# A change to a kernel

A Trainium2 kernel in raw Bass. Each change is traced through the code before it is run; then its result is given, and at the end why.

## The inputs

The reference program's inputs, by name, type and shape:

~~~text
x: float32 [64, 128, 128]
adj: float32 [128, 128]
L0_gnn_Wg0: float32 [128, 128]
L0_gnn_bg0: float32 [128]
L0_gnn_Wg1: float32 [128, 128]
L0_gnn_bg1: float32 [128]
L0_gnn_Wih: float32 [4, 512, 128]
L0_gnn_Whh: float32 [4, 512, 128]
L0_gnn_bih: float32 [4, 512]
L0_gnn_bhh: float32 [4, 512]
L1_gnn_W: float32 [128, 128]
L1_gnn_a: float32 [256, 1]
L2_gnn_Wqkv: float32 [128, 384]
L2_gnn_Wo: float32 [128, 128]
L3_gnn_W1: float32 [128, 128]
L3_gnn_b1: float32 [128]
L3_gnn_W2: float32 [128, 128]
L3_gnn_b2: float32 [128]
~~~

## The kernel

This version passes the check below. Parts that the changes do not touch are left out, as marked.

~~~python
from contextlib import ExitStack
import numpy as np
import concourse.bass as bass
from concourse import mybir
F32 = mybir.dt.float32
BF16 = mybir.dt.bfloat16
U32 = mybir.dt.uint32
ALU = mybir.AluOpType
ACT = mybir.ActivationFunctionType
AX = mybir.AxisListType
P = 128
B = 64
D = 128
GB = 4
NG = B // GB
W4 = GB * D
SKIPS = 4
ALPHA = 0.2
NEG = -1e30
EPS = 1e-5
BATCH = {1: 4, 2: 8, 3: 8, 4: 16}
STEPS = P - 2
POINTS = (32, 64, 64)
KB = 16
NB = P // 2 // KB
PACE = (5, 4, 4)
TWIST_PACE = 6
def ds(a, n):
    return slice(a, a + n)
def v4(t, s, f):
    return t[:, 0:s * 2 * f].rearrange("p (s c f) -> p s c f", s=s, c=2)
class Chain:
    def __init__(self, eng, sem, base=0):
        self.eng, self.sem, self.n = eng, sem, base
    def note(self, ins):
        self.n += 1
        ins.then_inc(self.sem, 1)
        return self.n
    def __call__(self, ins):
        self.eng.wait_ge(self.sem, self.note(ins))
STATS_AT = 0
PRE_AT = 6
FINISH_AT = 8
GRAPH_AT = 10
LSTM_AT = GRAPH_AT + 2 * NG + 1
def gates(s):
    return (0, 2, 1, 3) if s else (0, 2, 3)
class Unit:
    def __init__(self, p, it, s, h):
        self.p, self.it, self.s, self.h = p, it, s, h
        self.gb, self.nw = BATCH[p], P // p
        self.n = self.gb * self.nw
        self.b0 = (2 * it + h) * self.gb
# ... lines 54 to 80 left out
UNITS = timetable()
GATES_AT, PRODUCT_AT, FINISH_UNIT_AT = {}, {}, {}
# ... lines 83 to 87 left out
FIRST_MIXER_STEPS = max(STEPS, UNITS[-1].finish_at + 1)
N_GATES = UNITS[-1].k0 + len(gates(UNITS[-1].s))
HALVES = 2 * (NG + 1)
GAT_H, ATT_H = 0, HALVES + 2
N_HALVES = ATT_H + HALVES + 1
SLOTS = [("gat", k) for k in range(-1, NG + 1)] + [("root", 3)] + [("att", k) for k in range(-1, NG + 1)] + [("root", 4)]
def needs(slot):
    kind, k = slot
    if kind == "root":
        return (ATT_H if k == 3 else N_HALVES + 1) - 1
    h0 = GAT_H if kind == "gat" else ATT_H
    return h0 + (2 * k + 2 if k < NG else 2 * NG - 1)
def block_ends():
    ends, h = [], 0
    for ps in range(len(POINTS)):
        for b in range(NB):
            h += sum(1 for s in range(b * KB, (b + 1) * KB) if s % PACE[ps] == PACE[ps] - 1)
            ends.append(h)
        h += 2
    return ends
def slot_of_block(n):
    reach = block_ends()[n] + (0 if n % NB == NB - 1 else 2)
    return max(j for j in range(len(SLOTS)) if needs(SLOTS[j]) <= reach)
HIST_AFTER = max(j for j in range(len(SLOTS)) if needs(SLOTS[j]) <= block_ends()[NB - 1] + 2)
BLOCKS_AFTER = {}
for _n in range(len(POINTS) * NB):
    BLOCKS_AFTER.setdefault(slot_of_block(_n), []).append(_n)
def build(nc, A_, out_d):
    with ExitStack() as ctx:
        sb = lambda n, s, d=F32: ctx.enter_context(nc.sbuf_tensor(n, s, d))
        sem = lambda n: ctx.enter_context(nc.semaphore(n))
        sems = lambda names: [sem(n) for n in names.split()]
        bank = [ctx.enter_context(nc.psum_tensor(f"bank{i}", [P, 512], F32)) for i in range(8)]
        ident, low, upper, sub, ones, iota_f, limit_row = [sb(n, [P, P]) for n in "ident low upper sub ones iota_f limit_row".split()]
        identb = sb("identb", [P, P], BF16)
        half, grid, limit = sb("half", [P, 1]), sb("grid", [P, POINTS[0]]), sb("limit", [P, 1])
        adj, A, A1, Ln = [sb(n, [P, P]) for n in "adj A A1 Ln".split()]
        X3 = [sb(f"X3{i}", [P, 3]) for i in range(2)]
        sa, g2 = sb("sa", [P, 3]), sb("g2", [P, 2])
        V, GAM = sb("V", [P, P]), sb("GAM", [P, P])
        col = {n: sb("col_" + n, [P, 1]) for n in (
            "deg rowsum diag pos inv dinv root p nb den rec wn sg2 c u sgm mxe mxd mnd lo w cnt1 lam mn idx ss inr lmax sign gcol").split()}
        Nm, NT, XT, VT, D_, QT, TT_ = [sb(n, [P, P]) for n in "Nm NT XT VT D_ QT TT_".split()]
        W01, de, ne2p, eneg = sb("W01", [P, 2 * P]), sb("de", [P, 2 * P]), sb("ne2p", [P, P + 1]), sb("eneg", [P, P + 1])
        d2, n2 = sb("d2", [P, P // 2, 2]), sb("n2", [P, P // 2, 2])
# ... lines 133 to 138 left out
        en8, pc, qc, esg = sb("en8", [P, 8]), sb("pc", [P, 7]), sb("qc", [P, 7]), sb("esg", [P, 7])
        X, HT = sb("X", [P, B, D]), sb("HT", [P, B, P])
        adjT, wg0, wg1, w1T, w1, wo, l3w1, l3w2 = [sb(n, [P, P]) for n in "adjT wg0 wg1 w1T w1 wo l3w1 l3w2".split()]
        brow, rs4, bg4 = sb("brow", [1, 3, P]), sb("rs4", [1, GB, P]), sb("bg4", [1, GB, P])
        wih, whh = sb("wih", [P, SKIPS, 4, P]), sb("whh", [P, SKIPS, 4, P])
        bl, bias = sb("bl", [P, 2, SKIPS * 4]), sb("bias", [P, SKIPS * 4])
        avec, wa = sb("avec", [P, 2]), sb("wa", [P, 2])
# ... lines 146 to 150 left out
        T = [[sb(f"T{i}{k}", [P, W4]) for k in range(6)] for i in range(2)]
        sm = [sb(f"sm{i}", [P, 16]) for i in range(2)]
        G = [sb(f"G{i}", [P, 4, 512]) for i in range(2)]
        C = [sb(f"C{i}", [P, 512]) for i in range(2)]
        H = [sb(f"H{i}", [P, 512]) for i in range(2)]
        HTf = HT[:, :, :].rearrange("p b t -> p (b t)")
        DL = [g[:, :, :].rearrange("p a b -> p (a b)") for g in G]
        PB = [HTf[:, ds(2304 * i, 2304)] for i in range(2)]
        prod = HTf[:, ds(4608, 2048)]
        c_adj, x_in, w_in = sems("c_adj x_in w_in")
        out_done = [sem("out_done0"), sem("out_done1")]
        s_pool, s_const, identb_ready = sems("s_pool s_const identb_ready")
        deg_ps, dinv_in, dinv_rt, dinv_rep, ln_r, ln_t = sems("deg_ps dinv_in dinv_rt dinv_rep ln_r ln_t")
        x_ready, oh_ready, s_ready, gx_ready, sa_ready, root_ready, v_ready, vr_ready, p_ready, kk_ready, gam_ready, w_ready, wr_ready = sems(
            "x_ready oh_ready s_ready gx_ready sa_ready root_ready v_ready vr_ready p_ready kk_ready gam_ready w_ready wr_ready")
        td_in, td_rep, wy_ps, wy_sb, wy_v = sems("td_in td_rep wy_ps wy_sb wy_v")
        m_ready, dl_ready, p_done, pr_ready, sgn_ready, sum_ps, hist_in, hist_ps = sems(
            "m_ready dl_ready p_done pr_ready sgn_ready sum_ps hist_in hist_ps")
        lam_rdy, lam_ps, nrm_in, nrm_rt, z_rdy, z_ps, y_rdy, u_ps, u_sb = sems("lam_rdy lam_ps nrm_in nrm_rt z_rdy z_ps y_rdy u_ps u_sb")
        ch_e, ch_r, ch_n = sems("ch_e ch_r ch_n")
        stats_in, rstd_rt, ln_rdy, pre_pe, pre_sb = sems("stats_in rstd_rt ln_rdy pre_pe pre_sb")
        a_h, a_s0, a_u1, a_s1, a_h1, a_s2, a_u2, a_s3, a_out = [sem("a_" + n) for n in "h s0 u1 s1 h1 s2 u2 s3 out".split()]
        l_pe, l_act, l_ig, l_c, l_t, l_h = [sem("l_" + n) for n in "pe act ig c t h".split()]
        st_T, st_x = sem("st_T"), sem("st_x")
        g_h, g_T, g_hT, g_w, g_wh, g_m, g_e, g_PT, g_pT, g_o, g_x = [sem("g_" + n) for n in "h T hT w wh m e PT pT o x".split()]
        q_h, q_T, q_hT, q_g, q_gT, q_s, q_v, q_vs, q_m, q_e, q_PT, q_pT, q_o, q_x = [sem("q_" + n) for n in "h T hT g gT s v vs m e PT pT o x".split()]
        r_h, r_s0, r_a, r_s1, r_hid, r_s2, r_o2, r_s3, r_out = [sem("r_" + n) for n in "h s0 a s1 hid s2 o2 s3 out".split()]
        blk = ctx.enter_context(nc.Block())
        def half4(t):
            return t[:, :].rearrange("p (b d) -> p b d", b=GB)
        def gate_bank(k):
            return bank[2 + k % 6]
        @blk.sync
        def _(e):
            e.dma_start(adj[:, :], A_["adj"]).then_inc(c_adj, 16)
            for k in range(4):
                e.dma_start(X[:, ds(16 * k, 16), :], A_["x"][ds(16 * k, 16)].rearrange("b t d -> t b d")).then_inc(x_in, 16)
            for g in range(NG):
                e.wait_ge(r_out, g + 1)
                e.dma_start(out_d[ds(g * GB, GB)].rearrange("b t d -> t b d"), half4(T[g % 2][5])).then_inc(out_done[g % 2], 16)
            for s in out_done:
                e.wait_ge(s, 16 * NG // 2)
        @blk.gpsimd
        def _(e):
            e.memset(ones[:, :], 1.0).then_inc(s_pool, 1)
            e.memset(half[:, :], 0.5).then_inc(s_pool, 1)
            e.memset(V[:, STEPS:P], 0.0).then_inc(s_pool, 1)
            e.memset(GAM[:, STEPS:P], 0.0).then_inc(s_pool, 1)
            e.iota(iota_f[:, :], pattern=[[1, P]], base=0, channel_multiplier=0, allow_small_or_imprecise_dtypes=True).then_inc(s_pool, 1)
            e.iota(limit[:, :], pattern=[[0, 1]], base=-P, channel_multiplier=2, allow_small_or_imprecise_dtypes=True).then_inc(s_pool, 1)
            e.iota(limit_row[:, :], pattern=[[2, P]], base=-P, channel_multiplier=0, allow_small_or_imprecise_dtypes=True).then_inc(s_pool, 1)
            e.iota(grid[:, :], pattern=[[1, POINTS[0]]], base=0, channel_multiplier=POINTS[0], allow_small_or_imprecise_dtypes=True).then_inc(s_pool, 1)
            e.wait_ge(s_pool, 8)
            for t, op, base, cm, st in ((ident, ALU.is_equal, 0, 1, -1), (low, ALU.is_gt, 0, 1, -1), (upper, ALU.is_gt, 0, -1, 1), (sub, ALU.is_equal, -1, 1, -1)):
                e.affine_select(out=t[:, :], in_=ones[:, :], compare_op=op, fill=0.0, base=base, pattern=[[st, P]], channel_multiplier=cm).then_inc(s_const, 1)
            e.wait_ge(s_const, 4)
            e.tensor_copy(out=identb[:, :], in_=ident[:, :]).then_inc(identb_ready, 1)
            e.tensor_copy(out=X3[0][:, 1:2], in_=ident[:, 1:2]).then_inc(oh_ready, 1)
            e.wait_ge(dinv_in, 1)
            e.tensor_tensor(out=col["root"][:, :], in0=col["inv"][:, :], in1=half[:, :], op=ALU.pow).then_inc(dinv_rt, 1)
            e.wait_ge(dinv_rep, 1)
            for i in range(FIRST_MIXER_STEPS):
                if i < STEPS:
                    e.wait_ge(sa_ready, i + 1)
                    e.tensor_tensor(out=col["root"][:, :], in0=sa[:, 0:1], in1=half[:, :], op=ALU.pow).then_inc(root_ready, 1)
                if i < STEPS - 1:
                    e.wait_ge(gx_ready, i)
                    e.wait_ge(p_ready, i)
                    e.tensor_copy(out=X3[(i + 1) % 2][:, 1:2], in_=ident[:, ds(i + 2, 1)]).then_inc(oh_ready, 1)
                for x in PRODUCT_AT.get(i, []):
                    u, h, n = x.index, x.h, x.n
                    e.wait_ge(l_act, x.k0 + 2)
                    if u >= 2:
                        e.wait_ge(l_h, u - 1)
                    o = T[h][2] if x.s else C[h]
                    e.tensor_tensor(out=o[:, 0:n], in0=G[h][:, 0, 0:n], in1=G[h][:, 2, 0:n], op=ALU.mult).then_inc(l_ig, 1)
            for ps, f in enumerate(POINTS):
                def table(b):
                    n = ps * NB + b
                    if b == 0:
                        e.wait_ge(m_ready, ps + 1)
                    if n >= 2:
                        e.wait_ge(p_done, n - 1)
                    e.tensor_tensor(out=v4(DL[n % 2], KB, f), in0=M[:, 0:f].unsqueeze(1).unsqueeze(1).to_broadcast([P, KB, 2, f]),
                                    in1=d2[:, ds(b * KB, KB), :].unsqueeze(3).to_broadcast([P, KB, 2, f]), op=ALU.subtract).then_inc(dl_ready, 1)
                table(0)
                for b in range(NB):
                    if b < NB - 1:
                        table(b + 1)
                    n = ps * NB + b
                    e.wait_ge(p_done, n + 1)
                    if n:
                        e.wait_ge(sgn_ready, n)
                    pb = v4(PB[n % 2], KB + 2, f)
                    pr = v4(prod, KB, f)
                    if b < NB - 1:
                        e.tensor_tensor(out=pr, in0=pb[:, 1:KB + 1], in1=pb[:, 2:KB + 2], op=ALU.mult).then_inc(pr_ready, 1)
                    else:
                        e.tensor_tensor(out=pr[:, 0:KB - 1], in0=pb[:, 1:KB], in1=pb[:, 2:KB + 1], op=ALU.mult).then_inc(pr_ready, 1)
                        e.tensor_tensor(out=pr[:, KB - 1, 0], in0=pb[:, KB, 0], in1=pb[:, KB + 1, 0], op=ALU.mult).then_inc(pr_ready, 1)
            e.wait_ge(nrm_in, 1)
            e.tensor_tensor(out=col["root"][:, :], in0=col["inr"][:, :], in1=half[:, :], op=ALU.pow).then_inc(nrm_rt, 1)
        @blk.scalar
        def _(e):
# ... lines 255 to 266 left out
            def ln(g, done):
                for b in range(g * GB, (g + 1) * GB):
                    i = e.activation(T[g % 2][0][:, ds(b % GB * D, D)], X[:, b, :], ACT.Relu, bias=nbias[:, b:b + 1], scale=rstd[:, b:b + 1])
                i.then_inc(done, 1)
            def copy(dst, src, done):
                e.copy(out=dst[:, :], in_=src[:, :]).then_inc(done, 1)
            def root(n):
                e.wait_ge(stats_in, n)
                e.activation(rootv[:, :], var[:, :], ACT.Sqrt).then_inc(rstd_rt, 1)
            for i in range(FIRST_MIXER_STEPS):
# ... lines 277 to 281 left out
                if 0 <= g < NG and not odd:
                    e.wait_ge(a_s0, g + 1)
                    copy(T[g % 2][1], bank[2], a_u1)
                elif 0 <= g < NG:
                    if g + 1 < NG:
                        ln(g + 1, a_h)
                    e.wait_ge(a_s2, g + 1)
                    copy(T[g % 2][3], bank[4], a_u2)
                if i in FINISH_UNIT_AT:
# ... lines 291 to 337 left out
            for it in range(NG // 2):
# ... lines 339 to 344 left out
                for g in pair:
                    e.wait_ge(r_s1, g + 1)
                    e.activation(T[g % 2][2][:, :], bank[4 * (g % 2) + 1][:, :], ACT.Relu, bias=l3b1[:, 0:1]).then_inc(r_hid, 1)
        @blk.tensor
        def _(e):
            bc = lambda v: v.to_broadcast([P, P])
            mm = lambda out, l, r, start=True, stop=True: e.matmul(out, l, r, start=start, stop=stop)
            def each(dst, lhs, rhs, start=True):
                for b in range(GB):
                    i = mm(dst[:, ds(b * P, P)], lhs(b), rhs(b), start=start, stop=start or b == GB - 1)
                return i
            def turn(dst, src):
                for b in range(GB):
                    i = e.transpose(dst[:, ds(b * P, P)], src[:, ds(b * P, P)], ident[:, :])
                return i
            part = lambda t: (lambda b: t[:, ds(b * P, P)])
            whole = lambda t: (lambda b: t[:, :])
            e.wait_ge(c_adj, 16)
            e.wait_ge(s_const, 4)
            mm(bank[0][:, 0:1], adj[:, :], ones[:, 0:1]).then_inc(deg_ps, 1)
            e.wait_ge(dinv_rep, 1)
            mm(bank[1][:, 0:P], bc(col["dinv"][:, 0:1]), ident[:, :]).then_inc(dinv_rep, 1)
            e.wait_ge(ln_r, 1)
            e.transpose(bank[0][:, 0:P], Ln[:, :], ident[:, :]).then_inc(ln_t, 1)
            def one_off():
                e.wait_ge(w_in, 16 * 18)
                mm(bank[2][0:1, 0:P], ones[:, 0:1], adjT[:, :]).then_inc(pre_pe, 1)
                mm(bank[3][:, 0:2], w1T[:, :], avec[:, :]).then_inc(pre_pe, 1)
                mm(bank[4][:, 0:P], qkvT[:, 0, :], qkvT[:, 1, :]).then_inc(pre_pe, 1)
                mm(bank[5][:, 0:P], qkvT[:, 2, :], wo[:, :]).then_inc(pre_pe, 1)
                mm(bank[6][:, 0:P], ones[0:1, :], b2r[0:1, :]).then_inc(pre_pe, 1)
            def window(w):
                i, place = divmod(w, 3)
                g, odd = divmod(i - GRAPH_AT, 2)
                if i == PRE_AT and place == 0:
                    one_off()
                if 0 <= g < NG and not odd and place == 0:
                    if g == 0:
                        e.wait_ge(pre_sb, 7)
                    e.wait_ge(a_h, g + 1)
                    each(bank[2], part(T[g % 2][0]), whole(adjT)).then_inc(a_s0, 1)
                if 0 <= g - 1 < NG and not odd and place == 1:
                    g = g - 1
                    e.wait_ge(a_u2, g + 1)
                    e.wait_ge(a_out, g)
                    mm(bank[5][:, :], brow[0:1, 1, :], rs4[0:1, :, :], stop=False)
                    mm(bank[5][:, :], wg1[:, :], T[g % 2][3][:, :], start=False).then_inc(a_s3, 1)
                    g = g + 1
                if 0 <= g < NG and not odd and place == 2:
                    e.wait_ge(a_u1, g + 1)
                    mm(bank[3][:, :], brow[0:1, 2, :], bg4[0:1, :, :], stop=False)
                    each(bank[3], part(T[g % 2][1]), whole(wg0), start=False).then_inc(a_s1, 1)
                if 0 <= g < NG and odd and place == 1:
                    e.wait_ge(a_h1, g + 1)
                    each(bank[4], part(T[g % 2][2]), whole(adjT)).then_inc(a_s2, 1)
                for x, q in GATES_AT.get(w, []):
                    gate, k, n, h = gates(x.s)[q], x.k0 + q, x.n, x.h
                    if k == 0:
                        e.wait_ge(a_out, NG)
                    if q == 0 and x.needs is not None:
                        e.wait_ge(l_h, x.needs + 1)
                    if q == 0 and x.s:
                        e.wait_ge(l_h, x.index - 1)
                    if k >= 6:
                        e.wait_ge(l_act, k - 5)
                    o = gate_bank(k)[:, 0:n]
                    xs = HT[:, ds(x.b0, x.gb), x.s:x.s + (x.nw - 1) * x.p + 1:x.p]
                    i = mm(o.rearrange("p (b w) -> p b w", b=x.gb), wih[:, x.p - 1, gate, :], xs, stop=(x.s == 0))
                    if x.s:
                        i = mm(o, whh[:, x.p - 1, gate, :], H[h][:, 0:n], start=False)
                    i.then_inc(l_pe, 1)
            for i in range(FIRST_MIXER_STEPS):
                if i < STEPS:
                    xi = X3[i % 2]
                    e.wait_ge(x_ready, 2 * i + 2)
                    e.wait_ge(oh_ready, i + 1)
                    mm(bank[0][:, 0:3], bc(xi[:, 0:1]), xi[:, 0:3]).then_inc(s_ready, 1)
                    mm(bank[1][:, 0:2], A[:, :], xi[:, 0:2]).then_inc(gx_ready, 1)
                window(3 * i)
                if i < STEPS:
                    v = V[:, i:i + 1]
                    e.wait_ge(v_ready, i + 1)
                    mm(bank[0][:, ds(P, P)], bc(v), ident[:, :]).then_inc(vr_ready, 1)
                    e.wait_ge(p_ready, i + 1)
                    mm(bank[0][:, 4:5], bc(v), col["p"][:, :]).then_inc(kk_ready, 1)
                window(3 * i + 1)
                if i < STEPS:
                    e.wait_ge(w_ready, i + 1)
                    mm(bank[1][:, ds(P, P)], bc(col["wn"][:, 0:1]), ident[:, :]).then_inc(wr_ready, 1)
                window(3 * i + 2)
            e.wait_ge(l_h, len(UNITS))
            e.wait_ge(td_in, 2)
            mm(bank[3][:, 0:2 * P], ones[:, :], W01[:, :]).then_inc(td_rep, 1)
            mm(bank[0][:, 0:P], V[:, :], V[:, :]).then_inc(wy_ps, 1)
            e.transpose(bank[1][:, 0:P], V[:, :], ident[:, :]).then_inc(wy_ps, 1)
            def residual_turns(k):
                for g in range(3 * k, min(3 * k + 3, NG)):
                    if g >= 4:
                        e.wait_ge(st_x, g - 3)
                    for b in range(GB):
                        t = e.transpose(bank[4 + g % 4][:, ds(b * P, P)], HT[:, g * GB + b, :], ident[:, :])
                    t.then_inc(st_T, 1)
# ... lines 447 to 530 left out
        def _(e):
            c = lambda n: col[n][:, :]
            TT = lambda o, a, b, op: e.tensor_tensor(out=o, in0=a, in1=b, op=op)
            STT = lambda o, a, s, b, o0, o1: e.scalar_tensor_tensor(out=o, in0=a, scalar=s, in1=b, op0=o0, op1=o1)
            TS = lambda o, a, s1, s2, o0, o1=None: e.tensor_scalar(o, a, s1, s2, o0, *([o1] if o1 else []))
            link = Chain(e, ch_e)
            net = Chain(e, ch_n)
            def rows(b):
                return e.bn_stats(out=stat[:, b, :], in_=X[:, b, :])
            def stats_1():
                net(TT(mean[:, :], stat[:, :, 1], stat[:, :, 4], ALU.add))
                net(TT(dm[:, :], stat[:, :, 1], stat[:, :, 4], ALU.subtract))
                net(TT(var[:, :], stat[:, :, 2], stat[:, :, 5], ALU.add))
                net(TS(var[:, :], var[:, :], 1.0 / D, EPS, ALU.mult, ALU.add))
                net(TT(dm[:, :], dm[:, :], dm[:, :], ALU.mult))
                net(STT(var[:, :], dm[:, :], 0.25, var[:, :], ALU.mult, ALU.add))
                e.reciprocal(out=var[:, :], in_=var[:, :]).then_inc(stats_in, 1)
            def stats_2(n):
                e.wait_ge(rstd_rt, n)
                net(e.reciprocal(out=dm[:, :], in_=rootv[:, :]))
                net(TT(dm[:, :], dm[:, :], var[:, :], ALU.mult))
                net(TT(dm[:, :], dm[:, :], rootv[:, :], ALU.add))
                net(TS(rstd[:, :], dm[:, :], 0.5, None, ALU.mult))
                STT(nbias[:, :], mean[:, :], -0.5, rstd[:, :], ALU.mult, ALU.mult).then_inc(ln_rdy, 1)
            def one_off():
                net(TS(gmask[:, :], adj[:, :], 0.0, NEG, ALU.is_equal, ALU.mult))
                net(TS(cmask[:, :], upper[:, :], NEG, None, ALU.mult))
                net(TT(sq[:, :], ones[:, :], upper[:, :], ALU.subtract))
                net(TT(sq[:, :], sq[:, :], adj[:, :], ALU.mult))
                net(TT(cmask[:, :], cmask[:, :], sq[:, :], ALU.add))
                e.wait_ge(w_in, 16 * 18)
                net(TT(bias[:, :], bl[:, 0, :], bl[:, 1, :], ALU.add))
                e.wait_ge(pre_pe, 5)
                e.tensor_copy(out=brow[0:1, 2, :], in_=bank[2][0:1, 0:P]).then_inc(pre_sb, 1)
                e.tensor_copy(out=wa[:, :], in_=bank[3][:, 0:2]).then_inc(pre_sb, 1)
                e.tensor_copy(out=mqk[:, :], in_=bank[4][:, 0:P]).then_inc(pre_sb, 1)
                e.tensor_copy(out=wvo[:, :], in_=bank[5][:, 0:P]).then_inc(pre_sb, 1)
                e.tensor_copy(out=b2rep[:, :], in_=bank[6][:, 0:P]).then_inc(pre_sb, 1)
                e.wait_ge(pre_sb, 5)
                e.tensor_copy(out=rs4[:, :, :], in_=brow[0:1, 2:3, :].to_broadcast([1, GB, P])).then_inc(pre_sb, 1)
                e.tensor_copy(out=bg4[:, :, :], in_=brow[0:1, 0:1, :].to_broadcast([1, GB, P])).then_inc(pre_sb, 1)
            def first_mixer(i, place):
                g, odd = divmod(i - GRAPH_AT, 2)
                j = i - STATS_AT
                if place == 0 and 0 <= j < 8:
                    e.wait_ge(x_in, 64)
                    for b in range(8 * j, 8 * j + 8):
                        r = rows(b)
                    net(r)
                if place == 0 and i == PRE_AT + 1:
                    one_off()
                if place == 0 and i == FINISH_AT:
                    stats_1()
                if place == 2 and i == FINISH_AT:
                    stats_2(1)
                if place == 0 and odd and 0 <= g < NG:
                    e.wait_ge(a_s1, g + 1)
                    TS(T[g % 2][2][:, :], bank[3][:, :], 0.0, None, ALU.max).then_inc(a_h1, 1)
                if place == 2 and not odd and 0 <= g - 1 < NG:
                    e.wait_ge(a_s3, g)
                    TS(HT[:, ds((g - 1) * GB, GB), :].rearrange("p b d -> p (b d)"), bank[5][:, :], 0.0, None, ALU.max).then_inc(a_out, 1)
                if i in FINISH_UNIT_AT:
                    x = FINISH_UNIT_AT[i]
                    u, h, n = x.index, x.h, x.n
                    if place == 0 and x.s:
                        e.wait_ge(l_act, x.k0 + 3)
                        net(TT(C[h][:, 0:n], G[h][:, 1, 0:n], C[h][:, 0:n], ALU.mult))
                    if place == 1 and x.s:
                        e.wait_ge(l_ig, u + 1)
                        TT(C[h][:, 0:n], C[h][:, 0:n], T[h][2][:, 0:n], ALU.add).then_inc(l_c, 1)
                    if place == 2:
                        e.wait_ge(l_t, u + 1)
                        v3 = lambda a: a.rearrange("p (b w) -> p b w", b=x.gb)
                        o = v3(H[h][:, 0:n]) if x.s < x.p - 1 else HT[:, ds(x.b0, x.gb), x.p - 1:x.p - 1 + (x.nw - 1) * x.p + 1:x.p]
                        TT(o, v3(G[h][:, 3, 0:n]), v3(T[h][3][:, 0:n]), ALU.mult).then_inc(l_h, 1)
            def residual(g):
                e.wait_ge(st_T, g + 1)
                xg = X[:, ds(g * GB, GB), :]
                TT(xg, half4(bank[4 + g % 4]), xg, ALU.add).then_inc(st_x, 1)
                e.wait_ge(st_x, g + 1)
                for b in range(g * GB, (g + 1) * GB):
                    r = rows(b)
                net(r)
# ... lines 614 to 626 left out
            def gat_scores(g):
                t, bk, m = T[g % 2], bank[3 * (g % 2):], sm[g % 2]
                e.wait_ge(g_w, g + 1)
                net(e.tensor_copy(out=m[:, 0:GB], in_=bk[0][:, 0:GB]))
                for b in range(GB):
                    i = STT(t[3][:, ds(b * P, P)], bk[2][:, ds(b * P, P)], m[:, b:b + 1], gmask[:, :], ALU.add, ALU.add)
                net(i)
                net(STT(t[3][:, :], t[3][:, :], ALPHA, t[3][:, :], ALU.mult, ALU.max))
                e.tensor_reduce(out=m[:, 4:8], in_=half4(t[3]), axis=AX.X, op=ALU.max, negate=True).then_inc(g_m, 1)
            def att_scores(g):
                t, bk, m = T[g % 2], bank[3 * (g % 2):], sm[g % 2]
                e.wait_ge(q_v, g + 1)
                e.tensor_copy(out=H[g % 2][:, :], in_=bk[0][:, :]).then_inc(q_vs, 1)
                e.wait_ge(q_s, g + 1)
                net(STT(half4(t[3]), half4(bk[2]), float(D) ** -0.5, cmask[:, :].unsqueeze(1).to_broadcast([P, GB, P]), ALU.mult, ALU.add))
                e.tensor_reduce(out=m[:, 4:8], in_=half4(t[3]), axis=AX.X, op=ALU.max, negate=True).then_inc(q_m, 1)
# ... lines 643 to 666 left out
            link(e.tensor_tensor_reduce(out=A1[:, :], in0=adj[:, :], in1=ident[:, :], scale=1.0, scalar=0.0, op0=ALU.mult, op1=ALU.add, accum_out=c("diag")))
# ... lines 668 to 671 left out
            link(TS(c("inv"), c("deg"), 1e-30, None, ALU.max))
            e.reciprocal(out=c("inv"), in_=c("inv")).then_inc(dinv_in, 1)
            e.wait_ge(dinv_rt, 1)
            TT(c("dinv"), c("root"), c("pos"), ALU.mult).then_inc(dinv_rep, 1)
            e.wait_ge(dinv_rep, 2)
            link(STT(A1[:, :], ident[:, :], c("deg"), adj[:, :], ALU.mult, ALU.subtract))
            STT(Ln[:, :], A1[:, :], c("dinv"), bank[1][:, 0:P], ALU.mult, ALU.mult).then_inc(ln_r, 1)
            e.wait_ge(ln_t, 1)
            e.wait_ge(ln_r, 1)
            link(TT(A1[:, :], bank[0][:, 0:P], Ln[:, :], ALU.add))
            link(TS(A[:, :], A1[:, :], 0.5, None, ALU.mult))
            for i in range(FIRST_MIXER_STEPS):
                hh = i < STEPS
                if hh:
                    xi, v, gam = X3[i % 2], V[:, i:i + 1], GAM[:, i:i + 1]
                    TT(xi[:, 0:1], A[:, i:i + 1], low[:, i:i + 1], ALU.mult).then_inc(x_ready, 1)
                    TT(xi[:, 2:3], A[:, i:i + 1], low[:, i + 1:i + 2], ALU.mult).then_inc(x_ready, 1)
                first_mixer(i, 0)
                if hh:
                    e.wait_ge(s_ready, i + 1)
                    e.tensor_copy(out=sa[:, :], in_=bank[0][:, 0:3]).then_inc(sa_ready, 1)
                    e.wait_ge(sa_ready, i + 1)
                    link(TS(c("sg2"), sa[:, 1:2], 0.0, 2.0, ALU.is_ge, ALU.mult))
                    e.wait_ge(gx_ready, i + 1)
                    link(e.tensor_copy(out=g2[:, :], in_=bank[1][:, 0:2]))
                first_mixer(i, 1)
                if hh:
                    e.wait_ge(root_ready, i + 1)
                    link(STT(c("nb"), c("sg2"), 1.0, c("root"), ALU.subtract, ALU.mult))
                    STT(v, xi[:, 1:2], c("nb"), xi[:, 0:1], ALU.mult, ALU.add).then_inc(v_ready, 1)
                    STT(c("p"), g2[:, 1:2], c("nb"), g2[:, 0:1], ALU.mult, ALU.add).then_inc(p_ready, 1)
                    link(STT(c("den"), sa[:, 1:2], c("nb"), sa[:, 0:1], ALU.mult, ALU.add))
                    link(TS(c("den"), c("den"), 1e-30, None, ALU.max))
                    link(e.reciprocal(out=c("rec"), in_=c("den")))
                    STT(gam, sa[:, 2:3], 0.0, c("rec"), ALU.is_gt, ALU.mult).then_inc(gam_ready, 1)
                    e.wait_ge(kk_ready, i + 1)
                    e.wait_ge(gam_ready, i + 1)
                    link(TS(c("c"), bank[0][:, 4:5], gam, -0.5, ALU.mult, ALU.mult))
                    link(STT(c("u"), v, c("c"), c("p"), ALU.mult, ALU.add))
                    TS(c("wn"), c("u"), gam, -1.0, ALU.mult, ALU.mult).then_inc(w_ready, 1)
                    e.wait_ge(w_ready, i + 1)
                    e.wait_ge(vr_ready, i + 1)
                    link(STT(A1[:, :], bank[0][:, ds(P, P)], c("wn"), A[:, :], ALU.mult, ALU.add))
                first_mixer(i, 2)
                if hh:
                    e.wait_ge(wr_ready, i + 1)
                    link(STT(A[:, :], bank[1][:, ds(P, P)], v, A1[:, :], ALU.mult, ALU.add))
            TT(W01[:, 0:P], A[:, :], ident[:, :], ALU.mult).then_inc(td_in, 1)
            TT(W01[:, P:2 * P], A[:, :], sub[:, :], ALU.mult).then_inc(td_in, 1)
            e.wait_ge(td_rep, 1)
# ... lines 722 to 754 left out
            link(e.tensor_reduce(out=c("mxe"), in_=ee, axis=AX.X, op=ALU.max, apply_absolute_value=True))
            link(e.tensor_reduce(out=c("mxd"), in_=d, axis=AX.X, op=ALU.max))
            link(e.tensor_reduce(out=c("mnd"), in_=d, axis=AX.X, op=ALU.min))
# ... lines 758 to 761 left out
            link(e.tensor_scalar(c("sgm").bitcast(U32), c("w").bitcast(U32), 0x7f800000, 0x7f000000, ALU.bitwise_and, ALU.bitwise_xor))
# ... lines 763 to 828 left out
                    link(e.tensor_copy(out=c("cnt1"), in_=bank[6][:, 0:1]))
                else:
                    link(TS(red[:, 0:f], cnt[:, 0:f], limit[:, :], None, ALU.is_le))
                    link(e.tensor_reduce(out=c("cnt1"), in_=red[:, 0:f], axis=AX.X, op=ALU.add))
# ... lines 833 to 858 left out
            link(e.tensor_reduce(out=c("mn"), in_=gq[:, :], axis=AX.X, op=ALU.min))
            link(TS(msk[:, :], gq[:, :], c("mn"), None, ALU.is_le))
            link(STT(msk[:, :], msk[:, :], -1000.0, iota_f[:, :], ALU.mult, ALU.add))
            link(e.tensor_reduce(out=c("idx"), in_=msk[:, :], axis=AX.X, op=ALU.min))
# ... lines 863 to 870 left out
            link(e.tensor_tensor_reduce(out=sq[:, :], in0=zb[:, :], in1=zb[:, :], scale=1.0, scalar=0.0, op0=ALU.mult, op1=ALU.add, accum_out=c("ss")))
# ... lines 872 to 878 left out
            link(e.tensor_reduce(out=c("lmax"), in_=bank[6][:, 0:P], axis=AX.X, op=ALU.max, apply_absolute_value=True))
# ... lines 880 to 923 left out
def kernel(x, adj, L0_gnn_Wg0, L0_gnn_bg0, L0_gnn_Wg1, L0_gnn_bg1, L0_gnn_Wih, L0_gnn_Whh, L0_gnn_bih, L0_gnn_bhh,
# ... lines 925 to 939 left out
    A_ = {n: nc.dram_tensor(f"in_{n}", a.shape, F32, kind="ExternalInput").ap() for n, a in arrays.items()}
    out_d = nc.dram_tensor("out_x", (B, P, D), F32, kind="ExternalOutput").ap()
# ... lines 942 to 945 left out
~~~

## The check

Each version is built for the chip and then run in the instruction-level simulator with its race detector on. The run must end, and the outputs must be finite and agree with the reference within bounds. A version can fail by a data race, a semaphore race, a deadlock, NaN or inf, wrong values, a read of memory that it has not written, or a refusal by the build. The simulator fills memory that was never written with NaN and refuses most reads of bytes that still belong to an earlier tile. The race detector takes semaphore waits and drains, with what follows from them, as order. Queue order serves between TensorE's matmuls and transposes, except in the row-tile case below; on another engine it does not order a compute instruction's write after an earlier compute instruction's read, whatever the distance. It also counts as data races, when nothing orders them, two engines on one PSUM bank and 32-partition quadrant, reads included; two matmuls from different row tiles of one tiling mode into one bank and quadrant; and two Pool instructions in which different Q7 cores both read or both write the same 16 partitions, the cores being counted from each operand's start partition. A wait on an engine's compute instruction covers its earlier compute instructions. Most reads of SBUF or PSUM bytes last written under another tensor's name are refused, padding included.

## Change 1, to the kernel above

~~~diff
--- before.py
+++ after.py
@@ -123,10 +123,11 @@
         half, grid, limit = sb("half", [P, 1]), sb("grid", [P, POINTS[0]]), sb("limit", [P, 1])
         adj, A, A1, Ln = [sb(n, [P, P]) for n in "adj A A1 Ln".split()]
         X3 = [sb(f"X3{i}", [P, 3]) for i in range(2)]
+        vm, xm, xc = sb("vm", [P, 2]), sb("xm", [P, 2]), sb("xc", [P, 1])
         sa, g2 = sb("sa", [P, 3]), sb("g2", [P, 2])
         V, GAM = sb("V", [P, P]), sb("GAM", [P, P])
         col = {n: sb("col_" + n, [P, 1]) for n in (
-            "deg rowsum diag pos inv dinv root p nb den rec wn sg2 c u sgm mxe mxd mnd lo w cnt1 lam mn idx ss inr lmax sign gcol").split()}
+            "deg rowsum diag pos inv dinv root p nb den rec wn sg2 s0 c gv gp sgm mxe mxd mnd lo w cnt1 lam mn idx ss inr lmax sign gcol").split()}
         Nm, NT, XT, VT, D_, QT, TT_ = [sb(n, [P, P]) for n in "Nm NT XT VT D_ QT TT_".split()]
         W01, de, ne2p, eneg = sb("W01", [P, 2 * P]), sb("de", [P, 2 * P]), sb("ne2p", [P, P + 1]), sb("eneg", [P, P + 1])
         d2, n2 = sb("d2", [P, P // 2, 2]), sb("n2", [P, P // 2, 2])
@@ -139,7 +140,7 @@
         en8, pc, qc, esg = sb("en8", [P, 8]), sb("pc", [P, 7]), sb("qc", [P, 7]), sb("esg", [P, 7])
         X, HT = sb("X", [P, B, D]), sb("HT", [P, B, P])
         adjT, wg0, wg1, w1T, w1, wo, l3w1, l3w2 = [sb(n, [P, P]) for n in "adjT wg0 wg1 w1T w1 wo l3w1 l3w2".split()]
-        brow, rs4, bg4 = sb("brow", [1, 3, P]), sb("rs4", [1, GB, P]), sb("bg4", [1, GB, P])
+        brow, bias0, bias1 = sb("brow", [1, 3, P]), sb("bias0", [P, P]), sb("bias1", [P, P])
         wih, whh = sb("wih", [P, SKIPS, 4, P]), sb("whh", [P, SKIPS, 4, P])
         bl, bias = sb("bl", [P, 2, SKIPS * 4]), sb("bias", [P, SKIPS * 4])
         avec, wa = sb("avec", [P, 2]), sb("wa", [P, 2])
@@ -157,19 +158,20 @@
         DL = [g[:, :, :].rearrange("p a b -> p (a b)") for g in G]
         PB = [HTf[:, ds(2304 * i, 2304)] for i in range(2)]
         prod = HTf[:, ds(4608, 2048)]
-        c_adj, x_in, w_in = sems("c_adj x_in w_in")
+        c_adj, w_in = sems("c_adj w_in")
+        x_in = [sem(f"x_in{k}") for k in range(4)]
         out_done = [sem("out_done0"), sem("out_done1")]
         s_pool, s_const, identb_ready = sems("s_pool s_const identb_ready")
         deg_ps, dinv_in, dinv_rt, dinv_rep, ln_r, ln_t = sems("deg_ps dinv_in dinv_rt dinv_rep ln_r ln_t")
-        x_ready, oh_ready, s_ready, gx_ready, sa_ready, root_ready, v_ready, vr_ready, p_ready, kk_ready, gam_ready, w_ready, wr_ready = sems(
-            "x_ready oh_ready s_ready gx_ready sa_ready root_ready v_ready vr_ready p_ready kk_ready gam_ready w_ready wr_ready")
+        x_ready, a_ready, oh_ready, s_ready, gx_ready, sa_ready, root_ready, v_ready, vr_ready, p_ready, kk_ready, gam_ready, w_ready, wr_ready = sems(
+            "x_ready a_ready oh_ready s_ready gx_ready sa_ready root_ready v_ready vr_ready p_ready kk_ready gam_ready w_ready wr_ready")
         td_in, td_rep, wy_ps, wy_sb, wy_v = sems("td_in td_rep wy_ps wy_sb wy_v")
         m_ready, dl_ready, p_done, pr_ready, sgn_ready, sum_ps, hist_in, hist_ps = sems(
             "m_ready dl_ready p_done pr_ready sgn_ready sum_ps hist_in hist_ps")
         lam_rdy, lam_ps, nrm_in, nrm_rt, z_rdy, z_ps, y_rdy, u_ps, u_sb = sems("lam_rdy lam_ps nrm_in nrm_rt z_rdy z_ps y_rdy u_ps u_sb")
         ch_e, ch_r, ch_n = sems("ch_e ch_r ch_n")
         stats_in, rstd_rt, ln_rdy, pre_pe, pre_sb = sems("stats_in rstd_rt ln_rdy pre_pe pre_sb")
-        a_h, a_s0, a_u1, a_s1, a_h1, a_s2, a_u2, a_s3, a_out = [sem("a_" + n) for n in "h s0 u1 s1 h1 s2 u2 s3 out".split()]
+        a_h, a_s0, a_u1, a_s1, a_b0, a_h1, a_s2, a_u2, a_s3, a_b1, a_out = [sem("a_" + n) for n in "h s0 u1 s1 b0 h1 s2 u2 s3 b1 out".split()]
         l_pe, l_act, l_ig, l_c, l_t, l_h = [sem("l_" + n) for n in "pe act ig c t h".split()]
         st_T, st_x = sem("st_T"), sem("st_x")
         g_h, g_T, g_hT, g_w, g_wh, g_m, g_e, g_PT, g_pT, g_o, g_x = [sem("g_" + n) for n in "h T hT w wh m e PT pT o x".split()]
@@ -184,7 +186,7 @@
         def _(e):
             e.dma_start(adj[:, :], A_["adj"]).then_inc(c_adj, 16)
             for k in range(4):
-                e.dma_start(X[:, ds(16 * k, 16), :], A_["x"][ds(16 * k, 16)].rearrange("b t d -> t b d")).then_inc(x_in, 16)
+                e.dma_start(X[:, ds(16 * k, 16), :], A_["x"][ds(16 * k, 16)].rearrange("b t d -> t b d")).then_inc(x_in[k], 16)
             for g in range(NG):
                 e.wait_ge(r_out, g + 1)
                 e.dma_start(out_d[ds(g * GB, GB)].rearrange("b t d -> t b d"), half4(T[g % 2][5])).then_inc(out_done[g % 2], 16)
@@ -205,7 +207,7 @@
                 e.affine_select(out=t[:, :], in_=ones[:, :], compare_op=op, fill=0.0, base=base, pattern=[[st, P]], channel_multiplier=cm).then_inc(s_const, 1)
             e.wait_ge(s_const, 4)
             e.tensor_copy(out=identb[:, :], in_=ident[:, :]).then_inc(identb_ready, 1)
-            e.tensor_copy(out=X3[0][:, 1:2], in_=ident[:, 1:2]).then_inc(oh_ready, 1)
+            e.tensor_copy(out=X3[0][:, 2:3], in_=ident[:, 1:2]).then_inc(oh_ready, 1)
             e.wait_ge(dinv_in, 1)
             e.tensor_tensor(out=col["root"][:, :], in0=col["inv"][:, :], in1=half[:, :], op=ALU.pow).then_inc(dinv_rt, 1)
             e.wait_ge(dinv_rep, 1)
@@ -216,7 +218,7 @@
                 if i < STEPS - 1:
                     e.wait_ge(gx_ready, i)
                     e.wait_ge(p_ready, i)
-                    e.tensor_copy(out=X3[(i + 1) % 2][:, 1:2], in_=ident[:, ds(i + 2, 1)]).then_inc(oh_ready, 1)
+                    e.tensor_copy(out=X3[(i + 1) % 2][:, 2:3], in_=ident[:, ds(i + 2, 1)]).then_inc(oh_ready, 1)
                 for x in PRODUCT_AT.get(i, []):
                     u, h, n = x.index, x.h, x.n
                     e.wait_ge(l_act, x.k0 + 2)
@@ -282,7 +284,12 @@
                 if 0 <= g < NG and not odd:
                     e.wait_ge(a_s0, g + 1)
                     copy(T[g % 2][1], bank[2], a_u1)
-                elif 0 <= g < NG:
+                if 1 <= g <= NG and not odd:
+                    e.wait_ge(a_b1, g)
+                    e.activation(HT[:, ds((g - 1) * GB, GB), :].rearrange("p b d -> p (b d)"), T[(g - 1) % 2][4][:, :], ACT.Relu).then_inc(a_out, 1)
+                if 0 <= g < NG and odd:
+                    e.wait_ge(a_b0, g + 1)
+                    e.activation(T[g % 2][2][:, :], T[g % 2][5][:, :], ACT.Relu).then_inc(a_h1, 1)
                     if g + 1 < NG:
                         ln(g + 1, a_h)
                     e.wait_ge(a_s2, g + 1)
@@ -349,9 +356,9 @@
         def _(e):
             bc = lambda v: v.to_broadcast([P, P])
             mm = lambda out, l, r, start=True, stop=True: e.matmul(out, l, r, start=start, stop=stop)
-            def each(dst, lhs, rhs, start=True):
+            def each(dst, lhs, rhs):
                 for b in range(GB):
-                    i = mm(dst[:, ds(b * P, P)], lhs(b), rhs(b), start=start, stop=start or b == GB - 1)
+                    i = mm(dst[:, ds(b * P, P)], lhs(b), rhs(b))
                 return i
             def turn(dst, src):
                 for b in range(GB):
@@ -373,30 +380,33 @@
                 mm(bank[4][:, 0:P], qkvT[:, 0, :], qkvT[:, 1, :]).then_inc(pre_pe, 1)
                 mm(bank[5][:, 0:P], qkvT[:, 2, :], wo[:, :]).then_inc(pre_pe, 1)
                 mm(bank[6][:, 0:P], ones[0:1, :], b2r[0:1, :]).then_inc(pre_pe, 1)
+            def one_off_biases():
+                e.wait_ge(pre_sb, 5)
+                mm(bank[3][:, ds(P, P)], brow[0:1, 2, :], brow[0:1, 0, :]).then_inc(pre_pe, 1)
+                mm(bank[4][:, ds(P, P)], brow[0:1, 1, :], brow[0:1, 2, :]).then_inc(pre_pe, 1)
             def window(w):
                 i, place = divmod(w, 3)
                 g, odd = divmod(i - GRAPH_AT, 2)
                 if i == PRE_AT and place == 0:
                     one_off()
-                if 0 <= g < NG and not odd and place == 0:
+                if i == PRE_AT + 2 and place == 0:
+                    one_off_biases()
+                if not 0 <= g < NG:
+                    pass
+                elif not odd and place == 0:
                     if g == 0:
                         e.wait_ge(pre_sb, 7)
                     e.wait_ge(a_h, g + 1)
                     each(bank[2], part(T[g % 2][0]), whole(adjT)).then_inc(a_s0, 1)
-                if 0 <= g - 1 < NG and not odd and place == 1:
-                    g = g - 1
-                    e.wait_ge(a_u2, g + 1)
-                    e.wait_ge(a_out, g)
-                    mm(bank[5][:, :], brow[0:1, 1, :], rs4[0:1, :, :], stop=False)
-                    mm(bank[5][:, :], wg1[:, :], T[g % 2][3][:, :], start=False).then_inc(a_s3, 1)
-                    g = g + 1
-                if 0 <= g < NG and not odd and place == 2:
+                elif not odd and place == 2:
                     e.wait_ge(a_u1, g + 1)
-                    mm(bank[3][:, :], brow[0:1, 2, :], bg4[0:1, :, :], stop=False)
-                    each(bank[3], part(T[g % 2][1]), whole(wg0), start=False).then_inc(a_s1, 1)
-                if 0 <= g < NG and odd and place == 1:
+                    each(bank[3], part(T[g % 2][1]), whole(wg0)).then_inc(a_s1, 1)
+                elif odd and place == 1:
                     e.wait_ge(a_h1, g + 1)
                     each(bank[4], part(T[g % 2][2]), whole(adjT)).then_inc(a_s2, 1)
+                elif odd and place == 2:
+                    e.wait_ge(a_u2, g + 1)
+                    mm(bank[5][:, :], wg1[:, :], T[g % 2][3][:, :]).then_inc(a_s3, 1)
                 for x, q in GATES_AT.get(w, []):
                     gate, k, n, h = gates(x.s)[q], x.k0 + q, x.n, x.h
                     if k == 0:
@@ -416,17 +426,18 @@
             for i in range(FIRST_MIXER_STEPS):
                 if i < STEPS:
                     xi = X3[i % 2]
-                    e.wait_ge(x_ready, 2 * i + 2)
+                    e.wait_ge(x_ready, i + 1)
                     e.wait_ge(oh_ready, i + 1)
                     mm(bank[0][:, 0:3], bc(xi[:, 0:1]), xi[:, 0:3]).then_inc(s_ready, 1)
-                    mm(bank[1][:, 0:2], A[:, :], xi[:, 0:2]).then_inc(gx_ready, 1)
+                    e.wait_ge(a_ready, i + 1)
+                    mm(bank[1][:, 0:2], A[:, :], xi[:, 0:3:2]).then_inc(gx_ready, 1)
                 window(3 * i)
                 if i < STEPS:
                     v = V[:, i:i + 1]
                     e.wait_ge(v_ready, i + 1)
+                    e.wait_ge(p_ready, i + 1)
+                    mm(bank[1][:, 4:5], bc(v), col["p"][:, :]).then_inc(kk_ready, 1)
                     mm(bank[0][:, ds(P, P)], bc(v), ident[:, :]).then_inc(vr_ready, 1)
-                    e.wait_ge(p_ready, i + 1)
-                    mm(bank[0][:, 4:5], bc(v), col["p"][:, :]).then_inc(kk_ready, 1)
                 window(3 * i + 1)
                 if i < STEPS:
                     e.wait_ge(w_ready, i + 1)
@@ -566,29 +577,32 @@
                 e.tensor_copy(out=mqk[:, :], in_=bank[4][:, 0:P]).then_inc(pre_sb, 1)
                 e.tensor_copy(out=wvo[:, :], in_=bank[5][:, 0:P]).then_inc(pre_sb, 1)
                 e.tensor_copy(out=b2rep[:, :], in_=bank[6][:, 0:P]).then_inc(pre_sb, 1)
-                e.wait_ge(pre_sb, 5)
-                e.tensor_copy(out=rs4[:, :, :], in_=brow[0:1, 2:3, :].to_broadcast([1, GB, P])).then_inc(pre_sb, 1)
-                e.tensor_copy(out=bg4[:, :, :], in_=brow[0:1, 0:1, :].to_broadcast([1, GB, P])).then_inc(pre_sb, 1)
+            def one_off_biases():
+                e.wait_ge(pre_pe, 7)
+                e.tensor_copy(out=bias0[:, :], in_=bank[3][:, ds(P, P)]).then_inc(pre_sb, 1)
+                e.tensor_copy(out=bias1[:, :], in_=bank[4][:, ds(P, P)]).then_inc(pre_sb, 1)
             def first_mixer(i, place):
                 g, odd = divmod(i - GRAPH_AT, 2)
                 j = i - STATS_AT
-                if place == 0 and 0 <= j < 8:
-                    e.wait_ge(x_in, 64)
-                    for b in range(8 * j, 8 * j + 8):
+                if 0 <= j < 8:
+                    e.wait_ge(x_in[j // 2], 16)
+                    for b in range(8 * j + (0, 4, 6)[place], 8 * j + (4, 6, 8)[place]):
                         r = rows(b)
                     net(r)
                 if place == 0 and i == PRE_AT + 1:
                     one_off()
+                if place == 0 and i == PRE_AT + 3:
+                    one_off_biases()
                 if place == 0 and i == FINISH_AT:
                     stats_1()
                 if place == 2 and i == FINISH_AT:
                     stats_2(1)
                 if place == 0 and odd and 0 <= g < NG:
                     e.wait_ge(a_s1, g + 1)
-                    TS(T[g % 2][2][:, :], bank[3][:, :], 0.0, None, ALU.max).then_inc(a_h1, 1)
-                if place == 2 and not odd and 0 <= g - 1 < NG:
+                    TT(half4(T[g % 2][5]), half4(bank[3]), bias0[:, :].unsqueeze(1).to_broadcast([P, GB, P]), ALU.add).then_inc(a_b0, 1)
+                if place == 0 and not odd and 0 <= g - 1 < NG:
                     e.wait_ge(a_s3, g)
-                    TS(HT[:, ds((g - 1) * GB, GB), :].rearrange("p b d -> p (b d)"), bank[5][:, :], 0.0, None, ALU.max).then_inc(a_out, 1)
+                    TT(half4(T[(g - 1) % 2][4]), half4(bank[5]), bias1[:, :].unsqueeze(1).to_broadcast([P, GB, P]), ALU.add).then_inc(a_b1, 1)
                 if i in FINISH_UNIT_AT:
                     x = FINISH_UNIT_AT[i]
                     u, h, n = x.index, x.h, x.n
@@ -679,43 +693,53 @@
             e.wait_ge(ln_t, 1)
             e.wait_ge(ln_r, 1)
             link(TT(A1[:, :], bank[0][:, 0:P], Ln[:, :], ALU.add))
-            link(TS(A[:, :], A1[:, :], 0.5, None, ALU.mult))
+            TS(A[:, :], A1[:, :], 0.5, None, ALU.mult).then_inc(a_ready, 1)
+            e.wait_ge(a_ready, 1)
+            TT(X3[0][:, 0:2], A[:, 0:1].to_broadcast([P, 2]), low[:, 0:2], ALU.mult).then_inc(x_ready, 1)
             for i in range(FIRST_MIXER_STEPS):
                 hh = i < STEPS
+                first_mixer(i, 0)
                 if hh:
                     xi, v, gam = X3[i % 2], V[:, i:i + 1], GAM[:, i:i + 1]
-                    TT(xi[:, 0:1], A[:, i:i + 1], low[:, i:i + 1], ALU.mult).then_inc(x_ready, 1)
-                    TT(xi[:, 2:3], A[:, i:i + 1], low[:, i + 1:i + 2], ALU.mult).then_inc(x_ready, 1)
-                first_mixer(i, 0)
-                if hh:
                     e.wait_ge(s_ready, i + 1)
                     e.tensor_copy(out=sa[:, :], in_=bank[0][:, 0:3]).then_inc(sa_ready, 1)
                     e.wait_ge(sa_ready, i + 1)
-                    link(TS(c("sg2"), sa[:, 1:2], 0.0, 2.0, ALU.is_ge, ALU.mult))
+                    link.note(TS(c("sg2"), sa[:, 2:3], 0.0, 2.0, ALU.is_ge, ALU.mult))
+                    link(TS(c("s0"), sa[:, 0:1], 1e-30, None, ALU.max))
                     e.wait_ge(gx_ready, i + 1)
                     link(e.tensor_copy(out=g2[:, :], in_=bank[1][:, 0:2]))
                 first_mixer(i, 1)
                 if hh:
                     e.wait_ge(root_ready, i + 1)
                     link(STT(c("nb"), c("sg2"), 1.0, c("root"), ALU.subtract, ALU.mult))
-                    STT(v, xi[:, 1:2], c("nb"), xi[:, 0:1], ALU.mult, ALU.add).then_inc(v_ready, 1)
+                    STT(v, xi[:, 2:3], c("nb"), xi[:, 0:1], ALU.mult, ALU.add).then_inc(v_ready, 1)
                     STT(c("p"), g2[:, 1:2], c("nb"), g2[:, 0:1], ALU.mult, ALU.add).then_inc(p_ready, 1)
-                    link(STT(c("den"), sa[:, 1:2], c("nb"), sa[:, 0:1], ALU.mult, ALU.add))
-                    link(TS(c("den"), c("den"), 1e-30, None, ALU.max))
+                    link(STT(c("den"), sa[:, 2:3], c("nb"), c("s0"), ALU.mult, ALU.add))
                     link(e.reciprocal(out=c("rec"), in_=c("den")))
-                    STT(gam, sa[:, 2:3], 0.0, c("rec"), ALU.is_gt, ALU.mult).then_inc(gam_ready, 1)
+                    STT(gam, sa[:, 1:2], 0.0, c("rec"), ALU.is_gt, ALU.mult).then_inc(gam_ready, 1)
+                    e.wait_ge(gam_ready, i + 1)
+                    link.note(TS(c("gv"), v, gam, -1.0, ALU.mult, ALU.mult))
+                    link.note(TS(c("gp"), c("p"), gam, -1.0, ALU.mult, ALU.mult))
                     e.wait_ge(kk_ready, i + 1)
-                    e.wait_ge(gam_ready, i + 1)
-                    link(TS(c("c"), bank[0][:, 4:5], gam, -0.5, ALU.mult, ALU.mult))
-                    link(STT(c("u"), v, c("c"), c("p"), ALU.mult, ALU.add))
-                    TS(c("wn"), c("u"), gam, -1.0, ALU.mult, ALU.mult).then_inc(w_ready, 1)
+                    link(TS(c("c"), bank[1][:, 4:5], gam, -0.5, ALU.mult, ALU.mult))
+                    STT(c("wn"), c("gv"), c("c"), c("gp"), ALU.mult, ALU.add).then_inc(w_ready, 1)
+                    k = link.note(TT(vm[:, :], v.to_broadcast([P, 2]), low[:, i + 1:i + 3] if i < P - 3 else low[:, i + 1:i + 2].to_broadcast([P, 2]), ALU.mult))
                     e.wait_ge(w_ready, i + 1)
                     e.wait_ge(vr_ready, i + 1)
-                    link(STT(A1[:, :], bank[0][:, ds(P, P)], c("wn"), A[:, :], ALU.mult, ALU.add))
+                    k = link.note(STT(xc[:, :], bank[0][:, P + i + 1:P + i + 2], c("wn"), A[:, i + 1:i + 2], ALU.mult, ALU.add))
+                    ka = link.note(STT(A1[:, :], bank[0][:, ds(P, P)], c("wn"), A[:, :], ALU.mult, ALU.add))
+                    if i < STEPS - 1:
+                        e.wait_ge(ch_e, k)
+                        link(TT(xm[:, :], xc[:, :].to_broadcast([P, 2]), low[:, i + 1:i + 3], ALU.mult))
                 first_mixer(i, 2)
                 if hh:
                     e.wait_ge(wr_ready, i + 1)
-                    link(STT(A[:, :], bank[1][:, ds(P, P)], v, A1[:, :], ALU.mult, ALU.add))
+                    if i < STEPS - 1:
+                        STT(X3[(i + 1) % 2][:, 0:2], vm[:, :], bank[1][:, P + i + 1:P + i + 2], xm[:, :], ALU.mult, ALU.add).then_inc(x_ready, 1)
+                    else:
+                        e.wait_ge(ch_e, ka)
+                    STT(A[:, :], bank[1][:, ds(P, P)], v, A1[:, :], ALU.mult, ALU.add).then_inc(a_ready, 1)
+                    e.wait_ge(a_ready, i + 2)
             TT(W01[:, 0:P], A[:, :], ident[:, :], ALU.mult).then_inc(td_in, 1)
             TT(W01[:, P:2 * P], A[:, :], sub[:, :], ALU.mult).then_inc(td_in, 1)
             e.wait_ge(td_rep, 1)
~~~

### Trace

1. Hunks in the diff's order.
- Buffers: `vm`, `xm`, `xc` are added. Columns `s0`, `gv`, `gp` are added and `u` is dropped. `bias0`, `bias1` replace `rs4`, `bg4`.
- Semaphores: `x_in` becomes four; `a_ready`, `a_b0`, `a_b1` are new.
- Sync: chunk k of X increments `x_in[k]`.
- Pool: the one-hot column moves to X3 column 2.
- Scalar: it takes the two ReLUs, from `T[..][4]` into HT and from `T[..][5]` into `T[..][2]`.
- Tensor: `each` always starts; new `one_off_biases`; bank[5] work moves to odd windows, place 2; kk moves to `bank[1][:, 4:5]`; gx waits on `a_ready`.
- Vector: statistics are spread over three places, bias adds replace ReLUs, and the next column x is computed before A.

2. Space and names. `rs4` and `bg4` took 2048 B per partition each; the two biases take 512 B each, and the small tiles add a few dozen bytes, so SBUF use falls. The listed semaphores number under 130, below the 256 on the core, of which some are reserved. No printed line still uses `rs4`, `bg4` or `c("u")`.

3. X loads. Slice j covers batches 8j to 8j+8 and waits `x_in[j // 2]` for 16. At j=0, chunk 0 holds 0..15; at j=3, chunk 1 holds 16..31, and 24..31 is inside; at j=7, chunk 3 holds 48..63. The places take 4, 2 and 2 rows, which make 8. Each semaphore has one DMA, so 16 means that everything landed. `stats_1` at i=8 follows all of them, with `net(r)` closing each place.

4. Column meanings. X3 now holds x, x under the next mask, and the one-hot. The matmul gives sa = (x·x, x·x', x·e). The readers follow: `sg2` and `den` take `sa[:, 2:3]`, `gam` takes `sa[:, 1:2]`, and v takes `xi[:, 2:3]`. gx reads `xi[:, 0:3:2]`, two columns into `bank[1][:, 0:2]`, matching `g2`. `den` = |x·e|·root + max(x·x, 1e-30), never zero. `wn` = gv·c + gp = -gam(v·c + p), as before.

5. Next column. Is x for i+1 the new A column? New A[:, i+1] is A + v[i+1]·wn + wn[i+1]·v. `xc` holds the first two terms, from `bank[0][:, P + i + 1]`. `xm` masks it, and the last STT adds `vm` times `bank[1][:, P + i + 1]`, where the wn row lies. The masks are `low[:, i + 1:i + 3]`: 1:3 at i=0, 125:127 at i=124, in bounds. At i=125 the broadcast branch reads 126 only and no X3 is written. The first trip writes X3[0] from A column 0 with low 0:2. The values agree.

6. Vector's own hazards. `link.note` raises n without waiting, so each later wait must cover it. `sg2` is covered by `link` on `s0`. `gv` and `gp` are covered by `link` on `c`. `vm` and `xc` are covered by `e.wait_ge(ch_e, k)`, since k is rebound to `xc`, the later one. `A1` (ka) precedes `xm`, whose `link` waits on a higher count; at i=125 the else branch waits ka. The A write therefore follows every read of A by `xc` and `A1`, and PE's read through `gx_ready`. `e.wait_ge(a_ready, i + 2)` ends the trip, covering the X3 write and reads of `vm`, `xm` and `A1` before they are rewritten.

7. PE counts. `a_ready` is 1 before the loop and i+2 after trip i; PE at i waits i+1. `x_ready` is 1, then i+2 after trip i; PE waits i+1. Trip 125 needs x_ready 126, which trip 124 gives. No count is missing.

8. Banks 0 and 1. PE writes bank[0] for trip i+1 after `x_ready`, whose STT comes after the `A1` and `xc` reads of bank[0] on Vector; the wait covers these. Vector may then still read bank[1] for A, but PE's gx into bank[1] waits on `a_ready`. kk goes into bank[1] after `p_ready`, which follows `link` on the g2 copy. vr goes into bank[0] after `v_ready`, past the sa copy. The wn matmul goes into bank[1] after `w_ready`, past the `c` read of column 4. Every crossing has a wait. Each of these matmuls has start set and none accumulates, so clearing bits is harmless.

9. X3 and Pool. Pool writes column 2 of the next X3 after `gx_ready` i and `p_ready` i, so PE's two matmuls and Vector's v STT of the previous user are done. Vector writes columns 0:2 after the same trip's waits. The columns are disjoint, and PE waits for both `oh_ready` and `x_ready`.

10. Bias products. The old bank[3] matmul gave brow2[t]·bg0[f]; the new one has brow2 stationary and brow0 moving, giving the same. Bank[5] had brow1[f]·rs[t]; `bias1` is the same product. PE at i=8 waits `pre_sb` 5, after Vector's reads of banks 2 to 6 and the brow row 2 write; rows 0 and 1 follow `w_in`. Vector at i=9 waits `pre_pe` 7 and raises `pre_sb` to 7. PE's graph start at i=10 waits 7. The trip-8 window comes before Vector's trip 9, so there is no cycle.

11. Graph banks. Could PE overwrite bank[5] for g while Vector still reads g-1, now that `a_out` is not waited on? PE waits `a_u2` g+1. Scalar issues that copy after `e.wait_ge(a_b1, g)` at the even trip, and that is Vector's read. Closed. Bank[3] for g+1 follows PE's earlier `a_h1` wait, after `a_b0`. Bank[4] follows `a_u2`. Bank[2] follows `a_u1`.

12. T tiles. `T[..][5]` is rewritten two groups later; `a_s1` then rests on `a_u1`, after Scalar's older ReLU. `T[..][4]` rewriting waits `a_s3`, resting on `a_u2`, past the older `a_out` activation. `T[..][2]` is rewritten after Scalar waited `a_s2` of the previous group. `T[..][1]` reuse follows `a_b0`, which follows `a_s1`; `T[..][3]` reuse follows `a_b1`, which follows `a_s3`. Vector's one PSUM input per add is within the skill's PSUM page limit.

13. Order of waits. Vector at odd place 0 needs `a_s1` from PE's even place 2; PE at odd place 1 needs `a_h1`, and at place 2 `a_u2`; Vector at even place 0 needs `a_s3` from the trip before. All point backwards. At i=42, g=16, Vector adds group 15 and Scalar raises `a_out` to 16, which the first gate waits for. The gates' banks and HT reads follow that wait. The timetable is partly left out, but `LSTM_AT` = 43 is unchanged.

14. Weighing. No fault was found. The riskiest access is bank[5]'s rewrite without its old `a_out` wait, closed by Scalar's `e.wait_ge(a_b1, g)` before the `a_u2` copy; next is the early X3 handover, closed by `e.wait_ge(a_ready, i + 1)` on PE. The forecast is a pass, with residual doubt in unseen lines.

Verdict before the run: it passes the check (chance of passing: 88 in 100).

### Result

The version passed the check.

## Why change 1 passed

A near version failed with a semaphore race:

~~~text
SemaphoreRace: DVE (I-6306) waits for semaphore $101 x_in >= 16, which can be met by SP (I-53) (incremented it to 16) and also by SP (I-56) (incremented it to 64): on hardware the wait may pass after either.
~~~

From that version to this one (the hunks that bear on the fault; 7 others are left out):

~~~diff
--- before.py
+++ after.py
@@ -159,5 +159,6 @@
         PB = [HTf[:, ds(2304 * i, 2304)] for i in range(2)]
         prod = HTf[:, ds(4608, 2048)]
-        c_adj, x_in, w_in = sems("c_adj x_in w_in")
+        c_adj, w_in = sems("c_adj w_in")
+        x_in = [sem(f"x_in{k}") for k in range(4)]
         out_done = [sem("out_done0"), sem("out_done1")]
         s_pool, s_const, identb_ready = sems("s_pool s_const identb_ready")
@@ -186,5 +187,5 @@
             e.dma_start(adj[:, :], A_["adj"]).then_inc(c_adj, 16)
             for k in range(4):
-                e.dma_start(X[:, ds(16 * k, 16), :], A_["x"][ds(16 * k, 16)].rearrange("b t d -> t b d")).then_inc(x_in, 16)
+                e.dma_start(X[:, ds(16 * k, 16), :], A_["x"][ds(16 * k, 16)].rearrange("b t d -> t b d")).then_inc(x_in[k], 16)
             for g in range(NG):
                 e.wait_ge(r_out, g + 1)
@@ -581,5 +586,5 @@
                 j = i - STATS_AT
                 if 0 <= j < 8:
-                    e.wait_ge(x_in, 16 * (j // 2 + 1))
+                    e.wait_ge(x_in[j // 2], 16)
                     for b in range(8 * j + (0, 4, 6)[place], 8 * j + (4, 6, 8)[place]):
                         r = rows(b)
~~~

The statistics now begin before all of X has landed: `first_mixer` reads batches 8j to 8j+7 at trip j, while later chunks may still be in flight. In the passing version each chunk has its own semaphore. `dma_start(...).then_inc(x_in[k], 16)` is the only increment of `x_in[k]`, and `e.wait_ge(x_in[j // 2], 16)` waits for the full count. At j=3 the rows 24..31 lie in chunk 1 (16..31).

The near version kept one `x_in` and waited for `16 * (j // 2 + 1)`. Its message says that the wait for 16 can be met by I-53, which brought the count to 16, and also by I-56, which brought it to 64. These are likely the first and last of the four X loads.

The rule comes from the message and from the Trainium skill's DMA page: loads finish independently on up to 16 engines, so early increments of a later load can fill the count of an earlier one.

The kernel before the change also shared one `x_in`, but it waited for 64, the total of all four loads, which no partial set reaches. Stale rows on a chip under the near version: not run.

The trace in hindsight. The forecast was right. Step 3 decided it: "Each semaphore has one DMA, so 16 means that everything landed" is the property that the near version lacked, though step 14 ranked other accesses as riskiest. Step 5 is loose: it says that the first trip writes X3[0], but that write stands before the loop, and trip 0 writes X3[1]; nothing else rests on it. The recount agrees: chunks 16..31 and 48..63, a mask slice of 125:127 at i=124, `x_ready` 126 from trip 124, and `a_out` 16 at i=42. Step 13 leaned on the left-out timetable and said so. Step 10's "follow `w_in`" for `brow` rows 0 and 1 rests on loads that are not printed. The pass settles, for the simulator, the doubt about unseen lines and about `bank[5]` without its `a_out` wait.

To carry over. When one wait for the sum of several DMA loads is split into waits for partial sums, check that each load that can be in flight together with another has a semaphore of its own, or that each wait takes the total of all the loads on its semaphore, because a partial count on a shared one does not say which load has landed.
